# A change to a kernel

A Trainium2 kernel in raw Bass. Each change is traced through the code before it is run; then its result is given, and at the end why.

## The inputs

The reference program's inputs, by name, type and shape:

~~~text
x: float32 [2, 512, 1024]
ctx_4096: float32 [2, 1024, 1024]
g_xattn: float32 [1]
g_ffn: float32 [1]
L0_xattn_x1_scale: float32 [1]
L0_xattn_x1_zp: float32 [1]
L0_xattn_x2_scale: float32 [1]
L0_xattn_x2_zp: float32 [1]
L0_ffn_router_w: float32 [1024, 16]
L0_ffn_router_b: float32 [16]
L0_ffn_router_bias: float32 [16]
L0_ffn_ew1: float32 [16, 1024, 256]
L0_ffn_eb1: float32 [16, 256]
L0_ffn_ew2: float32 [16, 1024, 256]
L0_ffn_eb2: float32 [16, 256]
L0_ffn_ew3: float32 [16, 256, 1024]
L0_ffn_eb3: float32 [16, 1024]
L0_ffn_sw1: float32 [1024, 512]
L0_ffn_sb1: float32 [512]
L0_ffn_sw2: float32 [1024, 512]
L0_ffn_sb2: float32 [512]
L0_ffn_sw3: float32 [512, 1024]
L0_ffn_sb3: float32 [1024]
~~~

## The kernel

This version passes the check below. Parts that the changes do not touch are left out, as marked.

~~~python
import concourse.bass as bass
from concourse import mybir
from contextlib import ExitStack
F32, F16, I32, I16 = mybir.dt.float32, mybir.dt.float16, mybir.dt.int32, mybir.dt.int16
ALU = mybir.AluOpType
ACT = mybir.ActivationFunctionType
AX = mybir.AxisListType.X
P = 128
B, S, D = 2, 512, 1024
KC = D // P
NT = B * S // P
TB = NT // B
E, INTER = 16, 256
GROUPS = 4
SI = 2 * INTER
SC = SI // P
HC = INTER // P
TOPK = 2
SLOTS = TOPK
XLINKS = 3 + NT
QMAX = 255.0
HALF = 128.0
XS = 16.0
WS = 16.0
HS = 0.25
UPS = XS * WS
# ... lines 27 to 29 left out
def build(nc, x, ctx_in, g_xattn, g_ffn, x1_scale, x1_zp, x2_scale, x2_zp, router_w, router_b, router_bias,
# ... lines 31 to 35 left out
    with es:
        def sb(name, shape, dt):
            return es.enter_context(nc.sbuf_tensor(name, shape, dt))
        sems = {}
        def sem(name):
            sems[name] = es.enter_context(nc.semaphore(name))
            return sems[name]
        X = sb("X", [P, NT, D], F32)
# ... lines 44 to 46 left out
        rows = sb("rows", [P, 2, D], F32)
        areaQ = sb("areaQ", [P, 3072], F32)
        wrow = sb("wrow", [P, 2, 2 * D], F16)
        areaW = sb("areaW", [P, 8192], F32)
        SW3 = sb("SW3", [P, 2, SC, D], F16)
# ... lines 52 to 58 left out
        XT = view(areaT, 0, 8192, F16, "p (h k t) -> p h k t", h=2, k=KC)
        Q2 = view(area2, 0, 4096, F16, "p (k n) -> p k n", k=KC)
        Q1T = view(areaQ, 0, 2048, F16, "p (j k t) -> p j k t", j=TB, k=KC)
        QB = view(areaQ, 2048, 1024, F16, "p (a n) -> p a n", a=2)
        CTX0 = view(areaT, 0, 8192, F32, "p (k n) -> p k n", k=KC)
        SW = view(areaW, 0, 8192, F16, "p (h c k n) -> p h c k n", h=2, c=2 * SC, k=KC)
        HT = view(areaH, 0, 2048, F16, "p (h c t) -> p h c t", h=2, c=SC)
        W12F = ring[:, :, :].rearrange("p a n -> p (a n)").rearrange("p (k n) -> p k n", k=KC)
        W3F = [ring[:, 2 * j:2 * j + 2, :] for j in range(SLOTS)]
        W12S = [view(a, 0, 4096, F16, "p (h k n) -> p h k n", h=2, k=KC) for a in (area2, areaW)]
        W3S = [view(areaW, 4096 + 2048 * j, 2048, F16, "p (h c n) -> p h c n", h=2, c=HC) for j in range(SLOTS)]
        W3X = view(areaW, 0, 2048, F16, "p (h c n) -> p h c n", h=2, c=HC)
        HX = view(areaW, 2048, 2048, F16, "p (h c t) -> p h c t", h=2, c=HC)
# ... lines 72 to 81 stand in the diff
        RW = sb("RW", [P, KC, 2, E], F16)
        rb = sb("rb", [P, 2, E], F32)
        sbT = sb("sbT", [P, 2, SC], F32)
        sc6 = sb("sc6", [P, 8], F32)
        sc1 = sb("sc1", [6, 1], F32)
        scx = sb("scx", [6, P], F32)
        cf = sb("cf", [P, 16], F32)
        stats = sb("stats", [P, NT, 12], F32)
        mv = sb("mv", [P, NT, 2], F32)
        lnA = sb("lnA", [P, NT], F32)
        lnB = sb("lnB", [P, NT], F32)
# ... lines 93 to 97 left out
        idh = sb("idh", [P, P], F16)
        onesh = sb("onesh", [P, P], F16)
# ... lines 100 to 108 left out
        PS = es.enter_context(nc.psum_tensor("PS", [P, 8, 512], F32))
        def bank16(b):
            return PS[:, b, :].bitcast(F16).rearrange("p (k t) -> p k t", k=KC)
# ... lines 112 to 127 left out
        seen = small(E // 2, dt=F16)
        m16 = small(E)
        CE, spread = lg, t1
        sA = small(8 + E)
        sB = small(8 + E)
        GR = view(areaQ, 1024, 2048, F32, "p (j b t) -> p j b t", j=SLOTS, b=B)
# ... lines 134 to 139 stand in the diff
        DN_BANK = (6, 0, 2, 4, 6, 0, 2, 4)
        WROW = [wrow[:, i % 2, :] for i in range(NT)]
        for q in range(2):
            WROW[2 + q] = SW3[:, 0, 2 * q:2 * q + 2, :].rearrange("p a n -> p (a n)")
            WROW[TB + 2 + q] = ring[:, q, :].bitcast(F16)
        x_in = [sem(f"x_in{i}") for i in range(NT)]
        ring_in = [sem(f"ring_in{i}") for i in range(4)]
        c0_in = [sem(f"c0_in{i}") for i in range(KC)]
        small_in, bias_in = sem("small_in"), sem("bias_in")
        sc_wide, sc_T, sc_rdy = sem("sc_wide"), sem("sc_T"), sem("sc_rdy")
        consts, ident_rdy, v_chain = sem("consts"), sem("ident_rdy"), sem("v_chain")
# ... lines 151 to 158 stand in the diff
        r1_done = sem("r1_done")
        at_done, at_read = sem("at_done"), sem("at_read")
        ln_xs, ln_hi, ln_lo = sem("ln_xs"), sem("ln_hi"), sem("ln_lo")
        tk_T, tk_hi, tk_lo = sem("tk_T"), sem("tk_hi"), sem("tk_lo")
        rw_hi, rw_lo = sem("rw_hi"), sem("rw_lo")
        su_done, su_silu, su_hf, su_hi, su_lo = sem("su_done"), sem("su_silu"), sem("su_hf"), sem("su_hi"), sem("su_lo")
        sd_done, sd_read = sem("sd_done"), sem("sd_read")
        lg_done, lg_read, lg_sub, lg_exp = sem("lg_done"), sem("lg_read"), sem("lg_sub"), sem("lg_exp")
        m_rdy, cnt_done, el_rdy = sem("m_rdy"), sem("cnt_done"), sem("el_rdy")
        gate_rdy, gate_T, gateT_rdy, gd_out, g_in = sem("gate_rdy"), sem("gate_T"), sem("gateT_rdy"), sem("gd_out"), sem("g_in")
        s3_in, b3_in, eb_in = sem("s3_in"), sem("b3_in"), [sem("eb_in0"), sem("eb_in1")]
        w12_in, w12_hi, w12_lo = [sem(f"w12_in{q}") for q in range(4)], sem("w12_hi"), sem("w12_lo")
        w3_in, w3_hi, w3_lo = [sem("w3_in0"), sem("w3_in1")], sem("w3_hi"), sem("w3_lo")
        eu_done, eu_silu, eu_gated = sem("eu_done"), sem("eu_silu"), sem("eu_gated")
        eu_hf, eu_hi, eu_lo = sem("eu_hf"), sem("eu_hi"), sem("eu_lo")
        dn_done, y_rdy, y_out, rows_fin = sem("dn_done"), sem("y_rdy"), sem("y_out"), sem("rows_fin")
        further, x_chain = sem("further"), sem("x_chain")
        xw_in, xw_hi, xw_lo = [sem(f"xw_in{q}") for q in range(4)], sem("xw_hi"), sem("xw_lo")
        xw3_in, xw3_hi, xw3_lo = sem("xw3_in"), sem("xw3_hi"), sem("xw3_lo")
        xb_in, xg_rdy, xg_T, xgT_rdy = sem("xb_in"), sem("xg_rdy"), sem("xg_T"), sem("xgT_rdy")
        xgd_out, xg_in = sem("xgd_out"), sem("xg_in")
        xu_done, xu_silu, xu_gated = sem("xu_done"), sem("xu_silu"), sem("xu_gated")
        xu_hf, xu_hi, xu_lo = sem("xu_hf"), sem("xu_hi"), sem("xu_lo")
        xd_done, xd_read = sem("xd_done"), sem("xd_read")
        block = es.enter_context(nc.Block())
        CHUNKS = ([("sw", 0, c) for c in range(2 * SC)] + [("ctx", 1, k) for k in range(KC)]
# ... lines 185 to 191 left out
        def consumed(r):
            kind, b, k = CHUNKS[r]
            if kind == "ctx":
                return c_int, b * KC + k + 1
            if kind == "sw":
                return lo_done(k)
            return sw_lo, SW3_LO + k + 1
        def chosen(eng):
            eng.wait_ge(el_rdy, 1)
# ... lines 201 to 210 stand in the diff
                    sp.wait_ge(*consumed(r - 4))
                if kind == "sw":
                    w = sw1 if k % 2 == 0 else sw2
                    sp.dma_start(ring[:, r % 4, :].rearrange("p (k n) -> p k n", k=KC),
                                 w.rearrange("(k p) n -> p k n", p=P)[:, :, (k // 2) * P:(k // 2 + 1) * P])\
                        .then_inc(ring_in[r % 4], 16)
                    return
                rs = slice(k * P, (k + 1) * P)
                src = ctx_in[b, rs, :] if kind == "ctx" else sw3[rs, :]
# ... lines 220 to 227 stand in the diff
            sp.dma_start(rb[:, 1, :], router_bias.partition_broadcast(P)).then_inc(bias_in, 16)
            sp.dma_start(RW32[:, :, :], router_w.rearrange("(k p) e -> p k e", p=P)).then_inc(bias_in, 16)
            def turn_q1(i):
                sp.wait_ge(x_q, i + 1)
                if i == TB:
                    sp.wait_ge(at_done, TB)
                sp.dma_start_transpose(Q1T[:, i % TB, :, :], QB[:, i % 2, :]).then_inc(q1t_in[i % 2], 16)
            def turn_tokens(i):
                sp.wait_ge(ln_hi, i + 1)
                sp.wait_ge(ln_lo, i + 1)
# ... lines 238 to 315 left out
            for i in range(NT):
                if i < NT - 1:
                    sp.wait_ge(y_rdy, 2 * i + 2)
                    sp.dma_start(out_rows[i * P:(i + 1) * P, :], X[:, i, :]).then_inc(y_out, 16)
                    continue
                for h in range(2):
                    hs = slice(h * 512, (h + 1) * 512)
                    sp.wait_ge(y_rdy, 2 * i + h + 1)
                    sp.dma_start(out_rows[i * P:(i + 1) * P, hs], X[:, i, hs]).then_inc(y_out, 16)
            sp.wait_ge(y_out, 16 * (NT + 1))
        @block.gpsimd
        def _(pool):
            nc.gpsimd.memset(idf[:, :], 0.0).then_inc(consts, 1)
            pool.wait_ge(consts, 1)
            nc.gpsimd.affine_select(out=idf[:, :], in_=idf[:, :], compare_op=ALU.not_equal, fill=1.0, base=0,
                                    pattern=[[-1, P]], channel_multiplier=1).then_inc(ident_rdy, 1)
            nc.gpsimd.memset(idh[:, :], 0.0).then_inc(consts, 1)
            nc.gpsimd.memset(mhalf[:, :], -0.5).then_inc(consts, 1)
            nc.gpsimd.memset(onesh[:, :], 1.0).then_inc(consts, 1)
            pool.wait_ge(consts, 4)
            nc.gpsimd.affine_select(out=idh[:, :], in_=idh[:, :], compare_op=ALU.not_equal, fill=1.0, base=0,
                                    pattern=[[-1, P]], channel_multiplier=1).then_inc(ident_rdy, 1)
            nc.gpsimd.iota(iota[:, :], pattern=[[1, 32]], base=0, channel_multiplier=0,
                           allow_small_or_imprecise_dtypes=True).then_inc(consts, 1)
            nc.gpsimd.iota(desc[:, :], pattern=[[-1, E]], base=E, channel_multiplier=0,
                           allow_small_or_imprecise_dtypes=True).then_inc(consts, 1)
            def rstd(lo, n, tiles):
                pool.wait_ge(mv_rdy, tiles)
                nc.gpsimd.tensor_tensor(lnR[:, lo:lo + n], lnV[:, lo:lo + n], mhalf[:, 0:n], ALU.pow)\
# ... lines 345 to 356 stand in the diff
                pool.wait_ge(g_in, 16)
                pool.wait_ge(eu_silu, u + 1)
                nc.gpsimd.tensor_tensor(SA[:, u % 2, :], SA[:, u % 2, :], GR[:, j, b, :], ALU.mult).then_inc(eu_gated, 1)
            for u in range(8):
# ... lines 361 to 371 left out
        def _(act):
            scalars = (x1_scale, x1_zp, x2_scale, x2_zp, g_xattn, g_ffn)
            for n in range(len(scalars)):
                act.dma_start(sc1[n:n + 1, 0:1], scalars[n].rearrange("(a n) -> a n", a=1)).then_inc(small_in, 16)
            act.wait_ge(consts, 4)
            nc.scalar.activation(cf[:, 13:14], mhalf[:, 0:1], ACT.Silu)
# ... lines 378 to 384 stand in the diff
                                     scale=lnA[:, i:i + 1]).then_inc(x_int, 1)
            def quant_ctx(b, k):
                n = b * KC + k
                if b:
                    arrived(act, RING_AT["ctx", b, k])
                    src = ring[:, RING_AT["ctx", b, k] % 4, :]
                else:
                    act.wait_ge(c0_in[k], 16)
                    src = CTX0[:, k, :]
                if n >= 2:
                    act.wait_ge(q2_rdy, n - 1)
                nc.scalar.activation(QI[:, n % 2, :], src, ACT.Relu, bias=cf[:, 12:13],
                                     scale=cf[:, 2:3]).then_inc(c_int, 1)
            def hi_chunk(kind, k):
                r = RING_AT[kind, 0, k]
                arrived(act, r)
                if kind == "sw":
                    dst = SW[:, 0, k, :, :].rearrange("p k n -> p (k n)")
                else:
                    dst = SW3[:, 0, k, :]
# ... lines 405 to 423 stand in the diff
            def tk_lo_evac(i):
                act.wait_ge(tk_T, 2 * i + 2)
                nc.scalar.activation(XT[:, 1, :, i * P:(i + 1) * P], bank16(1), ACT.Copy).then_inc(tk_lo, 1)
            def su_silu_of(u):
# ... lines 428 to 430 left out
                nc.scalar.activation(SA[:, u % 2, :], PS[:, SU_BANK[u], :], ACT.Silu,
                                     bias=sbT[:, 0, u % SC:u % SC + 1], scale=1.0 / UPS).then_inc(su_silu, 1)
            def su_hi_of(u):
                act.wait_ge(su_hf, u + 1)
                if u == SC:
                    act.wait_ge(sd_done, TB)
                nc.scalar.activation(HT[:, 0, u % SC, :], SA[:, u % 2, :], ACT.Copy, scale=HS / UPS).then_inc(su_hi, 1)
            def small_work():
# ... lines 439 to 455 stand in the diff
                ln_rows(i)
                tk_hi_evac(i)
                tk_lo_evac(i)
                if i >= 2:
                    hi_chunk("sw", i + 2)
            for c in range(6, 8):
                hi_chunk("sw", c)
# ... lines 463 to 471 left out
            for k in range(4):
                quant_ctx(1, k)
            su_silu_of(2)
            quant_ctx(1, 4)
            quant_ctx(1, 5)
            su_hi_of(2)
# ... lines 478 to 483 stand in the diff
            su_hi_of(3)
            hi_chunk("sw3", 2)
            hi_chunk("sw3", 3)
# ... lines 487 to 490 left out
            def split_up_quarter(signal, count, got, j, q):
                act.wait_ge(signal, count)
                ks = slice(2 * q, 2 * q + 2)
                nc.scalar.activation(W12S[j][:, 0, ks, :], W12F[:, ks, :], ACT.Copy, scale=WS).then_inc(got, 1)
            def eu_silu_of(u):
# ... lines 496 to 503 left out
                nc.scalar.activation(SA[:, u % 2, :], PS[:, EU_BANK[u], :], ACT.Silu, bias=ebc[:, j, 0, u % 2:u % 2 + 1],
                                     scale=1.0 / UPS).then_inc(eu_silu, 1)
            def eu_hi_of(u):
                j, b, c = u // 4, u // 2 % 2, u % 2
                act.wait_ge(eu_hf, u + 1)
                nc.scalar.activation(HE[b][:, 0, j * HC + c, :], SA[:, u % 2, :], ACT.Copy, scale=HS / UPS)\
# ... lines 510 to 531 left out
            with act.If(n > SLOTS):
                act.wait_ge(eu_done, 8)
                with act.Fori(SLOTS, n) as a:
# ... lines 535 to 540 left out
                    for u in range(4):
                        act.wait_ge(xu_done, 4 * a - 8 + u + 1)
                        nc.scalar.activation(SA[:, u % 2, :], PS[:, 4 + 2 * (u % 2), :], ACT.Silu,
                                             bias=ebc[:, SLOTS, 0, u % 2:u % 2 + 1], scale=1.0 / UPS).then_inc(xu_silu, 1)
                        act.wait_ge(xu_hf, 4 * a - 8 + u + 1)
                        nc.scalar.activation(HX[:, 0, u % 2, u // 2 * S:(u // 2 + 1) * S], SA[:, u % 2, :], ACT.Copy,
                                             scale=HS / UPS).then_inc(xu_hi, 1)
# ... lines 548 to 553 left out
        def _(dve):
            chain = [0]
            def link(ins):
                chain[0] += 1
                ins.then_inc(v_chain, 1)
                dve.wait_ge(v_chain, chain[0])
            v = nc.vector
            norms = [0]
            def bn(i):
                for h in range(2):
                    ins = v.bn_stats(stats[:, i, 6 * h:6 * h + 6], X[:, i, h * 512:(h + 1) * 512])
                link(ins)
                link(v.bn_aggr(mv[:, i, :], stats[:, i, :]))
                v.tensor_scalar(lnV[:, i:i + 1], mv[:, i, 1:2], EPS, None, ALU.add).then_inc(mv_rdy, 1)
            def coefs(lo, n, scale_ap, scale, off_ap):
                sl = slice(lo, lo + n)
                norms[0] += 1
                dve.wait_ge(rstd_rdy, norms[0])
                link(v.tensor_scalar(lnA[:, sl], lnR[:, sl], scale_ap if scale_ap is not None else scale, None, ALU.mult))
                ins = v.scalar_tensor_tensor(lnB[:, sl], mv[:, sl, 0], -1.0, lnA[:, sl], ALU.mult, ALU.mult)
                if off_ap is None:
                    ins.then_inc(coef2, 1)
                    return
                link(ins)
                v.tensor_scalar(lnB[:, sl], lnB[:, sl], off_ap, None, ALU.add).then_inc(coef1, 1)
            def clamp_x(i):
                dve.wait_ge(x_int, i + 1)
                if i >= 2:
                    dve.wait_ge(q1_T, min(i - 1, TB))
                if i >= TB + 2:
                    dve.wait_ge(q1t_in[i % 2], 16)
                v.tensor_scalar(QB[:, i % 2, :], QI[:, 2 + i % 2, :], QMAX, -HALF, ALU.min, ALU.add).then_inc(x_q, 1)
            def evac_q1(i):
                dve.wait_ge(q1_T, i + 1)
                v.tensor_copy(Q1T[:, i, :, :], bank16(2 + i % 2)).then_inc(q1_rdy, 1)
            def clamp_ctx(b, k):
                dve.wait_ge(c_int, b * KC + k + 1)
# ... lines 591 to 597 stand in the diff
                if k == KC - 1:
                    ins.then_inc(s2_rdy, 1)
                else:
                    link(ins)
            def lo_chunk(kind, k):
                r = RING_AT[kind, 0, k]
                dve.wait_ge(sw_hi, (k if kind == "sw" else 2 * SC + k) + 1)
                if kind == "sw":
                    lo, hi = (SW[:, h, k, :, :].rearrange("p k n -> p (k n)") for h in (1, 0))
                else:
                    lo, hi = SW3[:, 1, k, :], SW3[:, 0, k, :]
                v.scalar_tensor_tensor(lo, ring[:, r % 4, :], WS, hi, ALU.mult, ALU.subtract).then_inc(sw_lo, 1)
            def row_terms(b):
                dve.wait_ge(r1_done, b + 1)
                v.tensor_scalar(r1[:, b * TB:(b + 1) * TB], PS[:, 3, 0:TB], cf[:, 7:8], cf[:, 6:7], ALU.mult, ALU.add)\
                    .then_inc(r1_rdy, 1)
            def shared_biases():
# ... lines 615 to 622 stand in the diff
                    .then_inc(at_read, 1)
                dve.wait_ge(at_read, i + 1)
            def ln2_lo(i):
                dve.wait_ge(ln_xs, i + 1)
                dve.wait_ge(ln_hi, i + 1)
                v.tensor_tensor(WROW[i][:, D:2 * D], rows[:, i % 2, :], WROW[i][:, 0:D], ALU.subtract)\
                    .then_inc(ln_lo, 1)
            def su_gate(u):
                dve.wait_ge(su_silu, u + 1)
                v.scalar_tensor_tensor(SA[:, u % 2, :], PS[:, SU_BANK[u] + 1, :], sbT[:, 1, u % SC:u % SC + 1],
                                       SA[:, u % 2, :], ALU.add, ALU.mult).then_inc(su_hf, 1)
            def su_low(u):
                dve.wait_ge(su_hi, u + 1)
                v.scalar_tensor_tensor(HT[:, 1, u % SC, :], SA[:, u % 2, :], HS / UPS, HT[:, 0, u % SC, :], ALU.mult,
                                       ALU.subtract).then_inc(su_lo, 1)
# ... lines 638 to 640 left out
            def sd_evac(i):
                dve.wait_ge(sd_done, i + 1)
                pb = SD_BANK[i]
                Xi = X[:, i, :].rearrange("p (h n) -> p h n", h=2)
                v.scalar_tensor_tensor(Xi, PS[:, pb:pb + 2, :], cf[:, 11:12], Xi, ALU.mult, ALU.add)\
# ... lines 646 to 721 left out
            def low_down(j):
                for q in range(HC):
                    dve.wait_ge(w3_hi, HC * j + q + 1)
                    v.scalar_tensor_tensor(W3S[j][:, 1, q, :], W3F[j][:, q, :], WS, W3S[j][:, 0, q, :], ALU.mult,
                                           ALU.subtract).then_inc(w3_lo, 1)
            def eu_gate(u):
                j = u // 4
                dve.wait_ge(eu_gated, u + 1)
                v.scalar_tensor_tensor(SA[:, u % 2, :], PS[:, EU_BANK[u] + 1, :], ebu[:, j, u % 2:u % 2 + 1],
                                       SA[:, u % 2, :], ALU.add, ALU.mult).then_inc(eu_hf, 1)
            def eu_low(u):
                j, b, c = u // 4, u // 2 % 2, u % 2
                dve.wait_ge(eu_hi, u + 1)
                v.scalar_tensor_tensor(HE[b][:, 1, j * HC + c, :], SA[:, u % 2, :], HS / UPS, HE[b][:, 0, j * HC + c, :],
                                       ALU.mult, ALU.subtract).then_inc(eu_lo, 1)
            def shared_row():
                dve.wait_ge(s3_in, 16)
                link(v.tensor_scalar(S3, S3, cf[:, 1:2], None, ALU.mult))
            def finish_rows(i):
                dve.wait_ge(ln_hi, i + 1)
                dve.wait_ge(b3_in, 32)
                link(v.scalar_tensor_tensor(X[:, i, :], X[:, i, :], r1[:, i:i + 1], S3, ALU.add, ALU.add))
                link(v.scalar_tensor_tensor(X[:, i, :], B3[0], tgate[:, 0, i:i + 1], X[:, i, :], ALU.mult, ALU.add))
                v.scalar_tensor_tensor(X[:, i, :], B3[1], tgate[:, 1, i:i + 1], X[:, i, :], ALU.mult, ALU.add)\
                    .then_inc(rows_fin, 1)
            def tile_out(i):
                pb = DN_BANK[i]
                for h in range(2):
                    hs = slice(h * 512, (h + 1) * 512)
                    dve.wait_ge(dn_done, 2 * i + h + 1)
                    v.scalar_tensor_tensor(X[:, i, hs], PS[:, pb + h, :], cf[:, 11:12], X[:, i, hs], ALU.mult, ALU.add)\
                        .then_inc(y_rdy, 1)
            dve.wait_ge(x_in[0], 16)
            bn(0)
            dve.wait_ge(small_in, 96)
            v.tensor_copy(scx[:, :], sc1[:, 0:1].to_broadcast([6, P])).then_inc(sc_wide, 1)
# ... lines 758 to 825 stand in the diff
            coefs(TB, 2, cf[:, 3:4], None, sc6[:, 1:2])
            for i in range(TB + 2, NT):
                dve.wait_ge(x_in[i], 16)
                bn(i)
            su_gate(0)
            lo_chunk("sw", 6)
            coefs(TB + 2, 2, cf[:, 3:4], None, sc6[:, 1:2])
            lo_chunk("sw", 7)
            clamp_x(TB)
            clamp_x(TB + 1)
# ... lines 836 to 838 left out
            clamp_ctx(1, 0)
            clamp_x(TB + 2)
            clamp_ctx(1, 1)
            clamp_x(TB + 3)
            for k in range(2, 4):
                clamp_ctx(1, k)
            su_gate(2)
            for k in range(4, 6):
                clamp_ctx(1, k)
            su_low(2)
            for k in range(6, KC):
                clamp_ctx(1, k)
# ... lines 851 to 892 left out
            with dve.If(n > SLOTS):
                with dve.Fori(SLOTS, n) as a:
# ... lines 895 to 906 left out
                    for u in range(4):
                        dve.wait_ge(xu_gated, 4 * a - 8 + u + 1)
                        v.scalar_tensor_tensor(SA[:, u % 2, :], PS[:, 5 + 2 * (u % 2), :], ebu[:, SLOTS, u % 2:u % 2 + 1],
                                               SA[:, u % 2, :], ALU.add, ALU.mult).then_inc(xu_hf, 1)
                        dve.wait_ge(xu_hi, 4 * a - 8 + u + 1)
                        ts = slice(u // 2 * S, (u // 2 + 1) * S)
                        v.scalar_tensor_tensor(HX[:, 1, u % 2, ts], SA[:, u % 2, :], HS / UPS, HX[:, 0, u % 2, ts], ALU.mult,
                                               ALU.subtract).then_inc(xu_lo, 1)
                    for q in range(HC):
                        dve.wait_ge(xw3_hi, 2 * a - 4 + q + 1)
                        v.scalar_tensor_tensor(W3X[:, 1, q, :], W3F[0][:, q, :], WS, W3X[:, 0, q, :], ALU.mult,
                                               ALU.subtract).then_inc(xw3_lo, 1)
                    for i in range(NT):
                        Xi = X[:, i, :].rearrange("p (h n) -> p h n", h=2)
                        dve.wait_ge(xd_done, 8 * a - 16 + i + 1)
                        linked(v.scalar_tensor_tensor(Xi, PS[:, 2 * (i % 2):2 * (i % 2) + 2, :], cf[:, 11:12], Xi, ALU.mult,
                                                      ALU.add))
                        v.scalar_tensor_tensor(X[:, i, :], B3[1], tgate[:, SLOTS, i:i + 1], X[:, i, :], ALU.mult, ALU.add)\
# ... lines 925 to 930 left out
        def _(pe):
            mm = nc.tensor.matmul
            pe.wait_ge(ident_rdy, 1)
            pe.wait_ge(sc_wide, 1)
            nc.tensor.transpose(PS[:, 3, 16:22], scx[:, :], idf[0:6, 0:6]).then_inc(sc_T, 1)
            pe.wait_ge(ident_rdy, 2)
            def transpose_q1(i):
                pe.wait_ge(x_q, i + 1)
                if i >= 2:
                    pe.wait_ge(q1_rdy, i - 1)
                if i == 1:
                    pe.wait_ge(sc_rdy, 1)
                for k in range(KC):
                    last = nc.tensor.transpose(bank16(2 + i % 2)[:, k, :], QB[:, i % 2, k * P:(k + 1) * P], idh[:, :])
# ... lines 945 to 958 stand in the diff
                else:
                    for j in range(2):
                        pe.wait_ge(q1t_in[j], 32)
                    pe.wait_ge(at_read, TB)
                for j in range(TB):
                    for k in range(KC):
                        last = mm(PS[:, 3, j:j + 1], Q1T[:, j, k, :], onesh[:, 0:1], start=(k == 0), stop=(k == KC - 1))
                last.then_inc(r1_done, 1)
            def bias_columns():
                pe.wait_ge(sbr_in, 32)
                nc.tensor.transpose(PS[:, 3, 8:16], sbr[:, :], idf[0:8, 0:8]).then_inc(sb_T, 1)
            def transpose_tokens(i):
# ... lines 971 to 975 left out
                for k in range(KC):
                    last = nc.tensor.transpose(bank16(0)[:, k, :], WROW[i][:, k * P:(k + 1) * P], idh[:, :])
                last.then_inc(tk_T, 1)
                pe.wait_ge(ln_lo, i + 1)
                if i:
                    pe.wait_ge(tk_lo, i)
                for k in range(KC):
                    last = nc.tensor.transpose(bank16(1)[:, k, :], WROW[i][:, D + k * P:D + (k + 1) * P], idh[:, :])
                last.then_inc(tk_T, 1)
            def shared_up(half, c, w, lo=0, hi=S):
                tk = slice(half * S + lo, half * S + hi)
                if half == 0 or c == 3:
                    pe.wait_ge(su_hf, half * SC + (c - 1 if half == 0 else 1))
                if half == 0:
                    pe.wait_ge(*lo_done(2 * c + w))
                for k in range(KC):
                    for n, (wp, xp) in enumerate(((0, 0), (0, 1), (1, 0))):
                        last = mm(PS[:, SU_BANK[half * SC + c] + w, lo:hi], SW[:, wp, 2 * c + w, k, :],
# ... lines 994 to 996 left out
            def first_blocks(i):
# ... lines 998 to 1010 left out
                for c in range(2):
                    for w in range(2):
                        pe.wait_ge(*lo_done(2 * c + w))
                        for k in range(KC):
                            last = mm(PS[:, 4 + 2 * c + w, tk], SW[:, 1, 2 * c + w, k, :], XT[:, 0, k, tk], start=False,
                                      stop=(k == KC - 1))
                    if i == TB - 1:
                        last.then_inc(su_done, 1)
            def shared_down(tile):
                pb, i = SD_BANK[tile], tile % TB
                for h in range(2):
                    hs = slice(h * 512, (h + 1) * 512)
                    for c in range(SC):
                        for n, (hp, wp) in enumerate(((0, 0), (1, 0), (0, 1))):
                            last = mm(PS[:, pb + h, :], HT[:, hp, c, i * P:(i + 1) * P], SW3[:, wp, c, hs],
                                      start=(c == 0 and n == 0), stop=(c == SC - 1 and n == 2))
                last.then_inc(sd_done, 1)
            def router(i):
                o = PS[:, 7, i * 2 * E:(i + 1) * 2 * E]
                for k in range(KC):
                    mm(o, XT[:, 0, k, i * P:(i + 1) * P], RW[:, k, :, :].rearrange("p h e -> p (h e)"),
                       start=(k == 0), stop=False)
                    last = mm(o[:, 0:E], XT[:, 1, k, i * P:(i + 1) * P], RW[:, k, 0, :], start=False,
# ... lines 1034 to 1075 stand in the diff
                first_blocks(i)
            for c in range(2, SC):
                for w in range(2):
# ... lines 1079 to 1096 stand in the diff
                pe.wait_ge(at_read, TB + (1, 2, 3, 1)[i])
                if i == 3:
                    pe.wait_ge(sd_read, 1)
# ... lines 1100 to 1113 left out
            mm(PS[:, 1, 0:E], onesh[:, :], seen, start=True, stop=True).then_inc(cnt_done, 1)
# ... lines 1115 to 1117 left out
            nc.tensor.transpose(PS[0:SLOTS * NT, 1, P:2 * P], gate[:, 0:SLOTS, :].rearrange("p j t -> p (j t)"), idf[:, :])\
# ... lines 1119 to 1122 left out
            def expert_up(u):
                j, b, c = u // 4, u // 2 % 2, u % 2
                if u == 0:
                    pe.wait_ge(su_hf, SC + 3)
                elif u == 1:
                    pe.wait_ge(gateT_rdy, 1)
                elif u == 2:
                    pe.wait_ge(su_hf, SC + 2)
# ... lines 1131 to 1134 left out
                for w in range(2):
                    cs = slice(w * INTER + c * P, w * INTER + (c + 1) * P)
                    for k in range(KC):
                        if k % 2 == 0 and u % 4 == 0 and w == 0:
                            pe.wait_ge(w12_lo, 4 * j + k // 2 + 1)
                        for n, (wp, xp) in enumerate(((0, 0), (0, 1), (1, 0))):
                            last = mm(PS[:, EU_BANK[u] + w, :], W12S[j][:, wp, k, cs], XT[:, xp, k, b * S:(b + 1) * S],
# ... lines 1142 to 1146 left out
            with pe.If(n > SLOTS):
                pe.wait_ge(eu_hf, 8)
                with pe.Fori(SLOTS, n) as a:
# ... lines 1150 to 1152 left out
                    for u in range(4):
                        if u >= 2:
                            pe.wait_ge(xu_hf, 4 * a - 8 + u - 1)
                        for w in range(2):
                            cs = slice(w * INTER + u % 2 * P, w * INTER + (u % 2 + 1) * P)
                            for k in range(KC):
                                for m, (wp, xp) in enumerate(((0, 0), (0, 1), (1, 0))):
                                    last = mm(PS[:, 4 + 2 * (u % 2) + w, :], W12S[0][:, wp, k, cs],
# ... lines 1161 to 1166 left out
                    for i in range(NT):
                        if i >= 2:
                            pe.wait_ge(xd_read, 8 * a - 16 + i - 1)
                        for h in range(2):
                            for c in range(HC):
                                for m, (hp, wp) in enumerate(((0, 0), (1, 0), (0, 1))):
                                    last = mm(PS[:, 2 * (i % 2) + h, :], HX[:, hp, c, i * P:(i + 1) * P],
# ... lines 1174 to 1177 left out
            def tile_down(i):
# ... lines 1179 to 1186 left out
                for h in range(2):
# ... lines 1188 to 1191 left out
                    for s, (ht, q, w3, c) in enumerate(parts):
                        for m, (hp, wp) in enumerate(((0, 0), (1, 0), (0, 1))):
                            last = mm(PS[:, DN_BANK[i] + h, :], ht[:, hp, q, ts], w3[:, wp, c, hs],
# ... lines 1195 to 1221 left out
~~~

## The check

Each version is built for the chip and then run in the instruction-level simulator with its race detector on. The run must end, and the outputs must be finite and agree with the reference within bounds. A version can fail by a data race, a semaphore race, a deadlock, NaN or inf, wrong values, a read of memory that it has not written, or a refusal by the build. The simulator fills memory that was never written with NaN and refuses most reads of bytes that still belong to an earlier tile.

## Change 1, to the kernel above

~~~diff
--- before.py
+++ after.py
@@ -72,10 +72,10 @@
         S3 = wrow[:, 0, :].bitcast(F32)
         QI = sb("QI", [P, 4, D], I16)
         S2 = sb("S2", [P, D], F16)
-        C1 = sb("C1", [P, 2, P], F16)
         sbr = sb("sbr", [8, P], F32)
         B3b = sb("B3b", [P, D], F32)
         B3 = [wrow[:, 1, :].bitcast(F32), B3b[:, :]]
+        CROW = B3b
         ebc = sb("ebc", [P, SLOTS + 1, 2, HC], F32)
         ebu = sb("ebu", [P, SLOTS + 1, HC], F32)
         RW32 = sb("RW32", [P, KC, E], F32)
@@ -134,6 +134,7 @@
         HE = [a[:, :, :].rearrange("p a n -> p (a n)").bitcast(F16).rearrange("p (h q t) -> p h q t", h=2, q=2 * HC)
               for a in (rows, QI)]
         AT_BANK = (0, 4, 6, 2, 0, 2, 4, 6)
+        CROW_BANK = (6, 4)
         SD_BANK = (0, 2, 4, 0)
         SU_BANK = (4, 6, 4, 6, 4, 2, 6, 4)
         EU_BANK = (6, 0, 2, 4, 6, 0, 2, 4)
@@ -151,8 +152,9 @@
         coef1, tanh_rdy, mv_rdy, rstd_rdy = sem("coef1"), sem("tanh_rdy"), sem("mv_rdy"), sem("rstd_rdy")
         var_eps = sem("var_eps")
         x_int, x_q, q1_T, q1_rdy = sem("x_int"), sem("x_q"), sem("q1_T"), sem("q1_rdy")
-        c_int, q2_rdy, s2_rdy, c1_rdy = sem("c_int"), sem("q2_rdy"), sem("s2_rdy"), sem("c1_rdy")
-        r1_rdy, x_r1, coef2 = sem("r1_rdy"), sem("x_r1"), sem("coef2")
+        c_int, q2_rdy, s2_rdy, crow_done = sem("c_int"), sem("q2_rdy"), sem("s2_rdy"), sem("crow_done")
+        r1_rdy, coef2, row_coef = sem("r1_rdy"), sem("coef2"), sem("row_coef")
+        crow_rdy, x0_row, x_row = sem("crow_rdy"), sem("x0_row"), sem("x_row")
         q1t_in, xt_in = [sem("q1t_in0"), sem("q1t_in1")], [sem(f"xt_in{i}") for i in range(TB)]
         sw_hi, sw_lo = sem("sw_hi"), sem("sw_lo")
         sbr_in, sb_T, sbT_rdy = sem("sbr_in"), sem("sb_T"), sem("sbT_rdy")
@@ -201,10 +203,22 @@
             return eng.value_load(nexp[0:1, 0:1], min_val=TOPK, max_val=E)
         @block.sync
         def _(sp):
-            for i in range(TB):
+            def load_tile(i):
                 sp.dma_start(X[:, i, :], x_t[i]).then_inc(x_in[i], 16)
-            for k in range(KC):
+            def load_ctx0(k):
                 sp.dma_start(CTX0[:, k, :], ctx_in[0, k * P:(k + 1) * P, :]).then_inc(c0_in[k], 16)
+            load_tile(0)
+            load_ctx0(0)
+            load_tile(1)
+            for k in range(1, 5):
+                load_ctx0(k)
+            load_tile(2)
+            load_ctx0(5)
+            load_ctx0(6)
+            load_tile(3)
+            load_ctx0(7)
+            sp.dma_start(sbr[0:SC, :], sb1.rearrange("(c p) -> c p", p=P)).then_inc(sbr_in, 16)
+            sp.dma_start(sbr[SC:2 * SC, :], sb2.rearrange("(c p) -> c p", p=P)).then_inc(sbr_in, 16)
             def load_chunk(r):
                 kind, b, k = CHUNKS[r]
                 if r >= 4:
@@ -220,8 +234,6 @@
                 sp.dma_start(ring[:, r % 4, :], src).then_inc(ring_in[r % 4], 16)
             for r in range(4):
                 load_chunk(r)
-            sp.dma_start(sbr[0:SC, :], sb1.rearrange("(c p) -> c p", p=P)).then_inc(sbr_in, 16)
-            sp.dma_start(sbr[SC:2 * SC, :], sb2.rearrange("(c p) -> c p", p=P)).then_inc(sbr_in, 16)
             for i in range(TB, NT):
                 sp.dma_start(X[:, i, :], x_t[i]).then_inc(x_in[i], 16)
             sp.dma_start(rb[:, 0, :], router_b.partition_broadcast(P)).then_inc(bias_in, 16)
@@ -345,12 +357,29 @@
                     .then_inc(rstd_rdy, 1)
             rstd(0, 1, 1)
             rstd(1, 1, 2)
-            rstd(2, 2, TB)
-            for i in range(TB):
+            def add_column_row(i):
+                pool.wait_ge(crow_rdy, i // TB + 1)
+                nc.gpsimd.tensor_tensor(X[:, i, :], X[:, i, :], CROW[:, :], ALU.add).then_inc(x_row, 1)
+            rstd(2, 1, 3)
+            rstd(3, 1, TB)
+            pool.wait_ge(x_int, TB)
+            add_column_row(1)
+            rstd(0, 1, TB + 1)
+            add_column_row(2)
+            rstd(1, 1, TB + 2)
+            add_column_row(3)
+            for i in range(2, TB):
                 rstd(i, 1, TB + i + 1)
             rstd(TB, 2, 2 * TB + 2)
             rstd(TB + 2, 2, 3 * TB)
-            for i in range(TB, NT):
+            pool.wait_ge(x_int, NT)
+            add_column_row(TB)
+            add_column_row(TB + 1)
+            rstd(TB, 1, 3 * TB + 1)
+            add_column_row(TB + 2)
+            rstd(TB + 1, 1, 3 * TB + 2)
+            add_column_row(TB + 3)
+            for i in range(TB + 2, NT):
                 rstd(i, 1, 2 * TB + i + 1)
             def gate_unit(u):
                 j, b = u // 4, u // 2 % 2
@@ -378,7 +407,7 @@
             act.wait_ge(sc_rdy, 1)
             nc.scalar.activation(cf[:, 0:2], sc6[:, 4:6], ACT.Tanh).then_inc(tanh_rdy, 1)
             def quant_x(i):
-                act.wait_ge(coef1, (1, 2, 3, 3, 4, 4, 5, 5)[i])
+                act.wait_ge(coef1, (1, 2, 3, 4, 5, 5, 6, 6)[i])
                 if i >= 2:
                     act.wait_ge(x_q, i - 1)
                 nc.scalar.activation(QI[:, 2 + i % 2, :], X[:, i, :], ACT.Relu, bias=lnB[:, i:i + 1],
@@ -405,19 +434,26 @@
                 nc.scalar.activation(dst, ring[:, r % 4, :], ACT.Copy, scale=WS).then_inc(sw_hi, 1)
             def ln_rows(i):
                 act.wait_ge(coef2, i + 1)
-                if i >= 2:
-                    act.wait_ge(ln_lo, i - 1)
-                nc.scalar.activation(rows[:, i % 2, :], X[:, i, :], ACT.Identity, bias=lnB[:, i:i + 1],
-                                     scale=lnA[:, i:i + 1]).then_inc(ln_xs, 1)
                 if i in (TB, TB + 1):
                     act.wait_ge(tk_T, 2 * TB)
                 if i >= TB + 2:
                     act.wait_ge(sw_lo, SW3_LO + SC)
                 nc.scalar.activation(WROW[i][:, 0:D], X[:, i, :], ACT.Identity, bias=lnB[:, i:i + 1],
                                      scale=lnA[:, i:i + 1]).then_inc(ln_hi, 1)
-            def evac_q1(i):
-                act.wait_ge(q1_T, i + 1)
-                nc.scalar.activation(Q1T[:, i, :, :], bank16(2 + i % 2), ACT.Copy).then_inc(q1_rdy, 1)
+                if i >= 2:
+                    act.wait_ge(ln_lo, i - 1)
+                nc.scalar.activation(rows[:, i % 2, :], X[:, i, :], ACT.Identity, bias=lnB[:, i:i + 1],
+                                     scale=lnA[:, i:i + 1]).then_inc(ln_xs, 1)
+            def column_row(b):
+                pb = CROW_BANK[b]
+                act.wait_ge(crow_done, b + 1)
+                act.wait_ge(row_coef, 1)
+                if b == 0:
+                    act.wait_ge(x0_row, 1)
+                else:
+                    act.wait_ge(x_row, TB - 1)
+                nc.scalar.activation(CROW[:, :].rearrange("p (h n) -> p h n", h=2), PS[:, pb:pb + 2, :], ACT.Copy,
+                                     scale=cf[:, 10:11]).then_inc(crow_rdy, 1)
             def tk_hi_evac(i):
                 act.wait_ge(tk_T, 2 * i + 1)
                 nc.scalar.activation(XT[:, 0, :, i * P:(i + 1) * P], bank16(0), ACT.Copy).then_inc(tk_hi, 1)
@@ -439,17 +475,17 @@
                 act.wait_ge(bias_in, 16 * 3)
                 nc.scalar.activation(RW[:, :, 0, :], RW32[:, :, :], ACT.Copy, scale=WS).then_inc(rw_hi, 1)
             act.wait_ge(tanh_rdy, 2)
+            quant_ctx(0, 0)
             quant_x(0)
-            quant_ctx(0, 0)
+            quant_ctx(0, 1)
             quant_x(1)
-            evac_q1(0)
-            quant_ctx(0, 1)
-            evac_q1(1)
+            for k in range(2, 6):
+                quant_ctx(0, k)
             quant_x(2)
-            quant_ctx(0, 2)
+            quant_ctx(0, 6)
+            quant_ctx(0, 7)
             quant_x(3)
-            for k in range(3, KC):
-                quant_ctx(0, k)
+            column_row(0)
             for c in range(4):
                 hi_chunk("sw", c)
             for i in range(TB):
@@ -478,6 +514,7 @@
             quant_ctx(1, 6)
             quant_ctx(1, 7)
             act.wait_ge(tk_T, 2 * TB)
+            column_row(1)
             su_silu_of(3)
             hi_chunk("sw3", 0)
             hi_chunk("sw3", 1)
@@ -591,7 +628,9 @@
                 if b and k == 0:
                     dve.wait_ge(at_done, TB)
                 v.tensor_scalar(Q2[:, k, :], QI[:, k % 2, :], QMAX, -HALF, ALU.min, ALU.add).then_inc(q2_rdy, 1)
-                dve.wait_ge(q2_rdy, b * KC + k + 1)
+                if b == 0:
+                    return
+                dve.wait_ge(q2_rdy, KC + k + 1)
                 if k == 0:
                     return
                 ins = v.tensor_tensor(S2[:, :], Q2[:, 0, :] if k == 1 else S2[:, :], Q2[:, k, :], ALU.add)
@@ -615,8 +654,18 @@
                 dve.wait_ge(sb_T, 1)
                 v.tensor_copy(sbT[:, 0, :], PS[:, 3, 8:8 + SC]).then_inc(sbT_rdy, 1)
                 v.tensor_scalar(sbT[:, 1, :], PS[:, 3, 8 + SC:8 + 2 * SC], UPS, None, ALU.mult).then_inc(sbT_rdy, 1)
+            def first_tile_row():
+                pb = CROW_BANK[0]
+                dve.wait_ge(crow_done, 1)
+                dve.wait_ge(x_int, 1)
+                X0 = X[:, 0, :].rearrange("p (h n) -> p h n", h=2)
+                v.scalar_tensor_tensor(X0, PS[:, pb:pb + 2, :], cf[:, 10:11], X0, ALU.mult, ALU.add).then_inc(x0_row, 1)
             def attend(i):
                 dve.wait_ge(at_done, i + 1)
+                if i == 0:
+                    dve.wait_ge(x0_row, 1)
+                else:
+                    dve.wait_ge(x_row, i)
                 pb = AT_BANK[i]
                 v.scalar_tensor_tensor(X[:, i, :].rearrange("p (h n) -> p h n", h=2), PS[:, pb:pb + 2, :], cf[:, 4:5],
                                        X[:, i, :].rearrange("p (h n) -> p h n", h=2), ALU.mult, ALU.add)\
@@ -758,68 +807,70 @@
             dve.wait_ge(sc_T, 1)
             v.tensor_copy(sc6[:, 0:6], PS[:, 3, 16:22]).then_inc(sc_rdy, 1)
             dve.wait_ge(sc_rdy, 1)
+            link(v.reciprocal(cf[:, 2:3], sc6[:, 2:3]))
+            v.tensor_copy(cf[:, 12:13], sc6[:, 3:4]).then_inc(tanh_rdy, 1)
             link(v.reciprocal(cf[:, 3:4], sc6[:, 0:1]))
             coefs(0, 1, cf[:, 3:4], None, sc6[:, 1:2])
-            link(v.reciprocal(cf[:, 2:3], sc6[:, 2:3]))
-            v.tensor_copy(cf[:, 12:13], sc6[:, 3:4]).then_inc(tanh_rdy, 1)
             dve.wait_ge(x_in[1], 16)
             bn(1)
+            clamp_ctx(0, 0)
             clamp_x(0)
             coefs(1, 1, cf[:, 3:4], None, sc6[:, 1:2])
+            evac_q1(0)
+            clamp_ctx(0, 1)
+            clamp_x(1)
+            link(v.tensor_scalar(cf[:, 8:9], sc6[:, 1:2], -1.0, HALF, ALU.mult, ALU.add))
+            clamp_ctx(0, 2)
+            evac_q1(1)
             dve.wait_ge(x_in[2], 16)
             bn(2)
-            clamp_ctx(0, 0)
-            clamp_x(1)
+            clamp_ctx(0, 3)
+            clamp_ctx(0, 4)
+            coefs(2, 1, cf[:, 3:4], None, sc6[:, 1:2])
+            dve.wait_ge(tanh_rdy, 2)
+            link(v.tensor_scalar(cf[:, 4:5], cf[:, 0:1], sc6[:, 0:1], sc6[:, 2:3], ALU.mult, ALU.mult))
+            v.tensor_scalar(cf[:, 10:11], cf[:, 4:5], cf[:, 8:9], None, ALU.mult).then_inc(row_coef, 1)
+            dve.wait_ge(row_coef, 1)
+            clamp_ctx(0, 5)
             dve.wait_ge(x_in[3], 16)
             bn(3)
-            clamp_ctx(0, 1)
-            coefs(2, 2, cf[:, 3:4], None, sc6[:, 1:2])
-            link(v.tensor_scalar(cf[:, 8:9], sc6[:, 1:2], -1.0, HALF, ALU.mult, ALU.add))
-            dve.wait_ge(consts, 6)
-            link(v.tensor_scalar(C1[:, 0, :], onesh[:, :], cf[:, 8:9], None, ALU.mult))
-            v.scalar_tensor_tensor(C1[:, 1, :], onesh[:, :], cf[:, 8:9], C1[:, 0, :], ALU.mult, ALU.subtract)\
-                .then_inc(c1_rdy, 1)
             clamp_x(2)
-            clamp_ctx(0, 2)
+            clamp_ctx(0, 6)
+            coefs(3, 1, cf[:, 3:4], None, sc6[:, 1:2])
             evac_q1(2)
+            clamp_ctx(0, 7)
             clamp_x(3)
-            clamp_ctx(0, 3)
+            first_tile_row()
             evac_q1(3)
-            clamp_ctx(0, 4)
-            clamp_ctx(0, 5)
-            dve.wait_ge(tanh_rdy, 2)
-            link(v.tensor_scalar(cf[:, 4:5], cf[:, 0:1], sc6[:, 0:1], sc6[:, 2:3], ALU.mult, ALU.mult))
-            clamp_ctx(0, 6)
+            attend(0)
+            bn(0)
             link(v.tensor_scalar(cf[:, 9:10], sc6[:, 3:4], -1.0, HALF, ALU.mult, ALU.add))
             link(v.tensor_scalar(cf[:, 7:8], cf[:, 4:5], cf[:, 9:10], None, ALU.mult))
             link(v.tensor_scalar(cf[:, 6:7], cf[:, 7:8], cf[:, 8:9], float(D), ALU.mult, ALU.mult))
             row_terms(0)
             shared_biases()
-            clamp_ctx(0, 7)
-            attend(0)
-            bn(0)
+            coefs(0, 1, None, XS, None)
             attend(1)
-            coefs(0, 1, None, XS, None)
-            bn(1)
             lo_chunk("sw", 0)
             ln2_lo(0)
+            bn(1)
+            lo_chunk("sw", 1)
+            lo_chunk("sw", 2)
             coefs(1, 1, None, XS, None)
+            lo_chunk("sw", 3)
             attend(2)
-            lo_chunk("sw", 1)
             bn(2)
             ln2_lo(1)
-            lo_chunk("sw", 2)
             coefs(2, 1, None, XS, None)
-            lo_chunk("sw", 3)
             attend(3)
+            bn(3)
             ln2_lo(2)
-            bn(3)
             link(v.tensor_scalar(cf[:, 11:12], cf[:, 1:2], 1.0 / DNS, None, ALU.mult))
             coefs(3, 1, None, XS, None)
+            lo_chunk("sw", 4)
+            ln2_lo(3)
             dve.wait_ge(x_in[TB], 16)
             bn(TB)
-            ln2_lo(3)
-            lo_chunk("sw", 4)
             dve.wait_ge(x_in[TB + 1], 16)
             bn(TB + 1)
             lo_chunk("sw", 5)
@@ -945,14 +996,20 @@
                 last.then_inc(q1_T, 1)
             def products(i, k):
                 for h in range(2):
-                    mm(PS[:, AT_BANK[i] + h, :], Q1T[:, i % TB, k, :], Q2[:, k, h * 512:(h + 1) * 512],
-                       start=(k == 0), stop=False)
-            def column_sums(i):
+                    last = mm(PS[:, AT_BANK[i] + h, :], Q1T[:, i % TB, k, :], Q2[:, k, h * 512:(h + 1) * 512],
+                              start=(k == 0), stop=(k == KC - 1))
+                if k == KC - 1:
+                    last.then_inc(at_done, 1)
+            def column_sums(k):
                 for h in range(2):
-                    for n in range(2):
-                        last = mm(PS[:, AT_BANK[i] + h, :], C1[:, n, :], S2[:, h * 512:(h + 1) * 512], start=False,
-                                  stop=(n == 1))
-                last.then_inc(at_done, 1)
+                    last = mm(PS[:, CROW_BANK[0] + h, :], onesh[:, :], Q2[:, k, h * 512:(h + 1) * 512],
+                              start=(k == 0), stop=(k == KC - 1))
+                if k == KC - 1:
+                    last.then_inc(crow_done, 1)
+            def column_row():
+                for h in range(2):
+                    last = mm(PS[:, CROW_BANK[1] + h, :], onesh[:, :], S2[:, h * 512:(h + 1) * 512], start=True, stop=True)
+                last.then_inc(crow_done, 1)
             def row_sums(b):
                 if b == 0:
                     pe.wait_ge(q1_rdy, TB)
@@ -1034,42 +1091,49 @@
                               stop=(k == KC - 1))
                 if i == NT - 1:
                     last.then_inc(lg_done, 1)
+            pe.wait_ge(consts, 4)
             transpose_q1(0)
+            pe.wait_ge(q2_rdy, 1)
+            column_sums(0)
+            pe.wait_ge(q1_rdy, 1)
+            products(0, 0)
+            pe.wait_ge(q2_rdy, 2)
+            column_sums(1)
+            products(0, 1)
             transpose_q1(1)
-            pe.wait_ge(q1_rdy, 1)
-            for k in range(2):
+            pe.wait_ge(q2_rdy, 3)
+            column_sums(2)
+            products(0, 2)
+            pe.wait_ge(q1_rdy, 2)
+            for k in range(3):
+                products(1, k)
+            for k in range(3, 6):
                 pe.wait_ge(q2_rdy, k + 1)
+                column_sums(k)
                 products(0, k)
-            pe.wait_ge(q1_rdy, 2)
-            for k in range(2):
                 products(1, k)
             transpose_q1(2)
-            pe.wait_ge(q2_rdy, 3)
-            products(0, 2)
-            products(1, 2)
+            for k in range(6, KC):
+                pe.wait_ge(q2_rdy, k + 1)
+                column_sums(k)
+                products(0, k)
+                products(1, k)
             transpose_q1(3)
             pe.wait_ge(q1_rdy, 3)
-            for k in range(3):
+            pe.wait_ge(crow_rdy, 1)
+            for k in range(4):
                 products(2, k)
-            for k in range(3, KC):
-                pe.wait_ge(q2_rdy, k + 1)
-                for i in range(TB - 1):
-                    products(i, k)
-                if k == 4:
-                    pe.wait_ge(q1_rdy, TB)
-                    bias_columns()
-                if k == 5:
-                    row_sums(0)
-            pe.wait_ge(c1_rdy, 1)
-            pe.wait_ge(s2_rdy, 1)
-            for i in range(TB - 1):
-                column_sums(i)
+            bias_columns()
+            row_sums(0)
+            for k in range(4, KC):
+                products(2, k)
             pe.wait_ge(r1_rdy, 1)
             pe.wait_ge(sbT_rdy, 2)
-            for k in range(KC):
+            for k in range(4):
                 products(TB - 1, k)
-            column_sums(TB - 1)
             transpose_tokens(0)
+            for k in range(4, KC):
+                products(TB - 1, k)
             for i in range(TB):
                 pe.wait_ge(tk_hi, i + 1)
                 pe.wait_ge(tk_lo, i + 1)
@@ -1079,18 +1143,21 @@
                     shared_up(0, c, w)
             row_sums(1)
             pe.wait_ge(q2_rdy, 2 * KC)
-            pe.wait_ge(s2_rdy, 2)
+            pe.wait_ge(s2_rdy, 1)
+            pe.wait_ge(su_hf, 3)
+            column_row()
             for i in range(TB, NT):
                 if i == TB:
                     pe.wait_ge(tk_hi, TB)
                     pe.wait_ge(tk_lo, TB)
                 if i == TB + 1:
                     pe.wait_ge(r1_rdy, B)
-                if i >= TB + 2:
-                    pe.wait_ge(su_hf, i - TB + 1)
+                if i == TB + 2:
+                    pe.wait_ge(crow_rdy, 2)
+                if i == TB + 3:
+                    pe.wait_ge(su_hf, SC)
                 for k in range(KC):
                     products(i, k)
-                column_sums(i)
             pe.wait_ge(su_lo, SC)
             pe.wait_ge(sw_lo, SW3_LO + SC)
             for i in range(TB):
~~~

### Trace

1. Hunks in diff order.
 - `C1` goes; `CROW = B3b` ([P, D] F32) takes a new role.
 - `CROW_BANK = (6, 4)`: banks 6,7 and 4,5.
 - Semaphores `c1_rdy` and `x_r1` go; `crow_done`, `row_coef`, `crow_rdy`, `x0_row`, `x_row` come.
 - SP: order of X, CTX0 and `sbr` loads.
 - Pool: `add_column_row` on X tiles 1 to 7; single-tile `rstd` calls.
 - ACT: `quant_x` coef1 counts, `ln_rows` order, `evac_q1` removed, `column_row(b)` added, new prologue order.
 - DVE: `clamp_ctx` returns early for b=0; `first_tile_row`; waits in `attend`; new prologue order; `consts >= 6` wait removed.
 - PE: `products` signals `at_done`; `column_sums(k)`, `column_row()`; new main order; waits before tiles TB to NT-1.

2. SP loads. Each load has its own semaphore or, for `sbr_in`, a wait for 32 (both loads). `sbr` now comes ahead of the ring chunks, and no load precedes a wait that it feeds. Clean.

3. Pool counts. `rstd` calls: 1, 1, 1, 1, then (0), (1), (2), (3), then two pairs, then four singles: 14 increments. DVE `coefs`: 4 + 4 + 2 + 4 = 14. The `mv_rdy` targets 1, 2, 3, 4, 5, 6, 7, 8, 10, 12, 13 to 16 match the `bn` order. The `quant_x` coef1 values (1,2,3,4,5,5,6,6) match four singles and two pairs.

4. Could the Pool add touch X[1] while ACT quantises it? `pool.wait_ge(x_int, TB)` needs `quant_x(3)`, which follows `quant_x(1)` on ACT's FIFO. Tiles 4 to 7 have `x_int >= NT`. The add is SBUF only, so legal on Pool. `attend(i)` waits `x_row >= i`, and the adds run in order 1,2,...,7, so x_row = i means tile i is added.

5. CROW reuse. `column_row(1)` overwrites CROW after `x_row >= TB - 1` = 3, i.e. adds 1, 2, 3 are finished. The adds of tiles 4 to 7 wait `crow_rdy >= 2`. B3b's later load stands in left-out lines; its expert choice follows the router, whose token inputs need tiles that were already added.

6. Banks 6,7 in the first half. PE `column_sums(0..7)` fill them; `crow_done` = 1. DVE `first_tile_row` reads them and signals `x0_row`; ACT `column_row(0)` waits `x0_row >= 1` before its read, so the two readers do not meet. PE waits `crow_rdy >= 1` before `products(2, 0)`, which writes bank 6. Ordered.

7. Prologue for deadlock. ACT: ctx0, x0, ctx1, x1, ctx2 to 5, x2, ctx6, ctx7, x3, column_row(0). DVE `clamp_ctx(0, 4)` needs c_int 5, whose ACT instruction n=4 needs q2_rdy 3, already given. `evac_q1(1)` needs q1_T 2; PE reaches `transpose_q1(1)` after q2_rdy 2, x_q 2. `evac_q1(2)` needs q1_T 3; PE reaches it after q2_rdy 6, x_q 3, q1_rdy 1, all issued earlier by DVE. `first_tile_row` needs q2_rdy 8, given. `evac_q1(3)` needs q1_T 4: x_q 4 and q1_rdy 2, given. `coefs(0, 1, None, XS, None)` needs Pool past `add_column_row(1)`, whose crow_rdy 1 rests only on earlier DVE work. No cycle.

8. Bank 3 in the first half. Writers: the scalar transpose, `transpose_q1(1)` and `(3)` through `bank16(3)`, `bias_columns` at `PS[:, 3, 8:16]`, `row_sums` at `PS[:, 3, j:j+1]`, `products(3, k)`. `bank16(3)` covers all 8 x 128 F16 = 2048 bytes, so fp32 columns 8 to 15 (bytes 32 to 63) lie in the first block. Does the transposed tile 3 leave before `bias_columns` writes? The old order had `pe.wait_ge(q1_rdy, TB)` directly before `bias_columns()`. That line is removed. The new order is `transpose_q1(3)`, `q1_rdy >= 3`, `crow_rdy >= 1`, `products(2, 0..3)`, `bias_columns()`, `row_sums(0)`.

9. Test every possible cover. `q1_rdy >= 3` is met by `evac_q1(0..2)`. `crow_rdy >= 1` comes from ACT after x0_row, and DVE issues `first_tile_row()` before `evac_q1(3)`, so x0_row says nothing of the latter. `bias_columns` is printed whole: its one wait is `sbr_in >= 32`, a DMA count. `row_sums(0)` holds `pe.wait_ge(q1_rdy, TB)`, but stands after `bias_columns()`. `products(2, k)` has no wait. So PE's transpose into `PS[:, 3, 8:16]` and DVE's `v.tensor_copy(Q1T[:, 3, :, :], bank16(3))` are unordered, on the same bytes. The Trainium skill's PSUM page says that accesses by two engines to one bank and quadrant at once are a collision that hardware does not arbitrate, and that bank × quadrant must be semaphore-guarded. If the copy is late, its values in Q1T are also corrupted. This is a real missing edge.

10. Rest of bank 3: `products(3, 0)` waits `r1_rdy >= 1` and `sbT_rdy >= 2`, both after DVE's reads. Fine.

11. Second half. PE `column_row()` fills banks 4,5 after `su_hf >= 3` (u=2 used bank 4). Tile 5 (banks 2,3) waits r1_rdy 2; tile 6 (4,5) waits crow_rdy 2; tile 7 (6,7) waits su_hf 4. `s2_rdy` is incremented only for b=1, and PE waits for 1. S2 sums eight values of magnitude at most 128, so at most 1024, exact in F16.

12. `ln_rows`: `ln_xs` now follows `ln_hi`, while `finish_rows` waits for `ln_hi` but not `ln_xs`. `ln2_lo(i)` on DVE waits `ln_xs >= i + 1`; for tiles 0 to 3 the calls are printed, the others are left out. No finding rests on this.

13. Removed `consts >= 6` on DVE: `iota` and `desc` precede the first `rstd` on Pool, and every `coefs` waits `rstd_rdy`. Their readers are left out; at most a weaker suspicion.

14. Weighing: counts and progress hold, and the new arithmetic is consistent. The missing edge of step 9 exists on every schedule as an unordered pair, early in the kernel, though values may survive if DVE is quick. The forecast is a data race on PSUM bank 3 between the bias transpose and the copy of Q1 tile 3.

Verdict before the run: it fails with a data race (chance of passing: 6 in 100).

### Result

The version failed with a data race.

~~~text
PsumBankConflict: PSUM bank conflict (core 0): PE WRITE(PS) and the earlier DVE READ(PS) both use PSUM bank 3, partitions 0-31, and nothing orders them: the earlier instruction is DVE instruction #53 and engine PE is only synchronized with DVE instructions through #52.
Prior Instruction I-947 : DVE TensorCopy wait:S[q1_T]>=4 out=[dt.float16@areaQ_set+3072:[[6144, 128], [1, 1024]]] in=[dt.float16@PS_set+3072:[[8192, 128], [1, 1024]]]  update:S[q1_rdy]++1
Current Instruction I-1802 :  PE Matmult wait:S[sbr_in]>=32 out=[dt.float32@PS_set+1544:[[4096, 128], [1, 8]]] in=[dt.float32@idf_set:[[128, 8], [1, 8]], dt.float32@sbr_set:[[128, 8], [1, 128]]] start_tensor_calc=True stop_tensor_calc=True is_transpose=True tile_size=(32, 128) tile_position=(0, 0)  update:S[sb_T]++1
~~~

## Trying a fix

Steps 8 and 9 found it: the bias transpose I-1802, waiting only `sbr_in` 32, meets copy I-947 of `bank16(3)` in PSUM bank 3. I-947 is DVE instruction #53; PE is synchronized through #52. The removed `q1_rdy >= TB` wait must again precede `bias_columns()`.

~~~diff
--- before.py
+++ after.py
@@ -1124,4 +1124,5 @@
             for k in range(4):
                 products(2, k)
+            pe.wait_ge(q1_rdy, TB)
             bias_columns()
             row_sums(0)
~~~

The fourth `q1_rdy` increment comes from `evac_q1(3)` itself, so the bias transpose follows the copy. That copy needs `transpose_q1(3)`, and on DVE only work fed by PE instructions already issued precedes it, so no cycle forms. `row_sums(0)` repeats the wait harmlessly. The remaining risk is a fault hidden behind this one: the reordered `ln_xs` and the reuse of `CROW` rest partly on left-out lines. A pass is likely. Chance of passing: 84 in 100.

The patched version passed the check.

The run confirms that the added wait cures the reported pair and that nothing else fails in the check; the patched version was not run on a chip. "only work fed by PE instructions already issued" is false: `clamp_x(3)` is fed by ACT's `quant_x(3)` and `bn(3)` by a load. Only the unsafe overlap goes. Raising the earlier `q1_rdy` wait from 3 to `TB` would also hold back `products(2, 0..3)`.

## Why change 1 failed

The deciding rule, in the message and on the Trainium skill's PSUM page, is that two engines on one bank and quadrant must be ordered. Before the change, `pe.wait_ge(q1_rdy, TB)` directly before `bias_columns()` gave that order. On the chip an overlap raises an error and can return wrong data, so the outputs could be wrong whenever the two overlap. They could also be wrong without an overlap if the transpose writes first, because the copy then reads bias columns in place of part of Q1 tile 3. Neither was run there.

The trace in hindsight. The forecast was right. Steps 8 and 9 decided it and name the reported pair. Step 7 has one false phrase: "crow_rdy 1 rests only on earlier DVE work". `column_row(0)` also waits for `crow_done`, which PE's eight `column_sums` give, and follows `quant_x(3)` on ACT; the absence of a cycle still holds. Step 2 has its last clause before "Clean" the wrong way round: a load should precede the waits that it feeds, and the moved loads stand behind no wait on SP. The recounts of 14 `rstd` calls, the `mv_rdy` targets and the bank bytes stand. The pass of the patched version settles, for the simulator, the doubts on the reuse of `CROW` (step 5), on `finish_rows` waiting for `ln_hi` but not `ln_xs` (step 12), and on the dropped `consts` wait (step 13). Steps 3 (the last four `coefs` and `bn` calls), 5, 12 and 13 rested partly on left-out lines.

To carry over. When a reordering moves or drops a wait, check for each following access to a shared PSUM bank that a remaining wait covers the other engines' earlier accesses, reads and writes alike, to the same bank and quadrant. A signal from an instruction that comes before such an access on its engine does not cover it.
